# A change to a kernel

A Trainium2 kernel in raw Bass. Each change is traced through the code before it is run; then its result is given, and at the end why.

## The inputs

From the reference program:

~~~python
kernel_name = 'mk_vit_tower_d1_tok_img1024_r4_24adf9'
~~~

The reference program's inputs, by name, type and shape:

~~~text
x: float32 [64, 3, 96, 96]
L0_tok_cls_token: float32 [1, 1, 256]
L0_tok_cls_pos_embedding: float32 [1, 1, 256]
L0_tok_ln1_g: float32 [768]
L0_tok_ln1_b: float32 [768]
L0_tok_W: float32 [768, 256]
L0_tok_bias: float32 [256]
L0_tok_ln2_g: float32 [256]
L0_tok_ln2_b: float32 [256]
L0_attn_gamma: float32 [256]
L0_attn_w_qkv: float32 [256, 3072]
L0_attn_w_out: float32 [1024, 256]
L0_ffn_gate_w: float32 [16, 256]
L0_ffn_gate_b: float32 [16]
L0_ffn_We1: float32 [16, 256, 128]
L0_ffn_be1: float32 [16, 128]
L0_ffn_We2: float32 [16, 128, 256]
L0_ffn_be2: float32 [16, 256]
L0_ffn_We3: float32 [16, 256, 128]
L0_ffn_be3: float32 [16, 128]
L0_ffn_ws1: float32 [256, 256]
L0_ffn_bs1: float32 [256]
L0_ffn_ws2: float32 [256, 256]
L0_ffn_bs2: float32 [256]
L0_ffn_ws3: float32 [256, 256]
L0_ffn_bs3: float32 [256]
~~~

## The kernel

This version passes the check below. Parts that the changes do not touch are left out, as marked.

~~~python
from contextlib import ExitStack
import numpy as np
import concourse.bass as bass
from concourse import mybir
F32 = mybir.dt.float32
F16 = mybir.dt.float16
ALU = mybir.AluOpType
ACT = mybir.ActivationFunctionType
AX = mybir.AxisListType
B, C, IMG, PATCH = 64, 3, 96, 16
HP = IMG // PATCH
NPATCH = HP * HP
SEQ = NPATCH + 1
D = 256
PD = C * PATCH * PATCH
HEADS, DH = 16, 64
DI = HEADS * DH
E, INTER = 16, 128
NE = E + 2
P = 128
KD = D // P
KP = PD // P
KI = DI // P
GI = 3
PR = GI * NPATCH
R = GI * SEQ
TILES = -(-B // GI)
LAST_B0 = B - GI
G = TILES // 2
N2 = 2 * R
UNITS = 8
HU = HEADS // 4
assert TILES == 2 * G and 3 * (TILES - 1) > LAST_B0
EPS = 1e-5
WS = 64.0
# ... lines 36 to 40 left out
NB = (2 * MOST + E * (P - 1)) // P
STEPS = 6
KMAX = -(-MOST // P)
# ... lines 44 to 46 left out
def constants():
# ... lines 48 to 53 left out
    rows = np.zeros((P, D), np.float32)
    rows[:PR] = np.tile(pe, (GI, 1))
# ... lines 56 to 66 left out
    route = np.zeros((P, 256 + KMAX + NB + P + TILES), np.float32)
# ... lines 68 to 85 left out
def done(per, g, k):
    return per * g + (k + 1)
def build(nc, a, out):
    x = a["x"]
    ctx = ExitStack()
    with ctx:
        def sb(name, shape, dt=F32):
            return ctx.enter_context(nc.sbuf_tensor(name, shape, dt))
        def bank(name, shape, dt=F32):
            return ctx.enter_context(nc.psum_tensor(name, shape, dt))
        def sem(name):
            return ctx.enter_context(nc.semaphore(name))
        wtok = sb("wtok", [P, 2, KP, D], F16)
        wqkv = sb("wqkv", [P, 2, KD, 3 * DI], F16)
# ... lines 100 to 102 left out
        wgate = sb("wgate", [P, 2, KD, E], F16)
        ident = sb("ident", [P, P])
# ... lines 105 to 107 left out
        addrow = sb("addrow", [P, D])
        g2row = sb("g2row", [P, D])
        biasrow = sb("biasrow", [P, D])
        g1col = sb("g1col", [P, KP])
        b1col = sb("b1col", [P, KP])
        gamcol = sb("gamcol", [P, KD])
# ... lines 114 to 120 stand in the diff
        full = rtab[0:R, 256:256 + KMAX]
        iota_b = rtab[0:R, 256 + KMAX:256 + KMAX + NB]
        iota_s = rtab[0:R, 256 + KMAX + NB:256 + KMAX + NB + P]
        rowid = rtab[0:R, 256 + KMAX + NB + P:256 + KMAX + NB + P + TILES]
        tri = sb("tri", [P, 2, R], F16)
        power = sb("power", [P, 5])
        scrap = sb("scrap", [P, 15])
        hrows = sb("hrows", [P, TILES, D])
# ... lines 129 to 141 left out
        arena = sb("arena", [P, 4 * DI + 6 * HU * R + 4 * HU * R + 2 * KI * N2], F16)
# ... lines 143 to 151 left out
        addrow2, addrow3 = early[:, 0:D], early[:, D:2 * D]
        brow, onerow = early[0:1, 2 * D:3 * D], early[0:1, 3 * D:3 * D + R]
        b1wide = early[:, 4 * D:4 * D + KP * R].rearrange("p (k r) -> p k r", k=KP)
# ... lines 155 to 169 left out
        qkf = qk[:, :, :, :].rearrange("p a c n -> p (a c n)").bitcast(F32)
        TE = TILES * E
        def rt(k):
# ... lines 173 to 181 stand in the diff
        weights = sb("weights", [P, 2, TILES])
        slots = sb("slots", [P, TILES, 2], mybir.dt.int32)
# ... lines 184 to 187 left out
        hot_b = arena[0:R, 0:T2 * NB].rearrange("p (j b) -> p j b", j=T2)
        hot_s = arena[0:R, T2 * NB:T2 * (NB + P)].rearrange("p (j s) -> p j s", j=T2)
# ... lines 190 to 196 stand in the diff
        xrow = xin[:, :, :].rearrange("p t n -> p (t n)").rearrange("p (s d) -> p s d", s=STEPS)
        yrow = qkf[:, 0:STEPS * D].rearrange("p (s d) -> p s d", s=STEPS)
        bsilu = qkf[:, 1536:1792].rearrange("p (s n) -> p s n", s=2)
# ... lines 200 to 206 stand in the diff
        front_ps = bank("front", [P, 512])
        back_ps = bank("back", [P, 512])
        score_ps = [bank(f"score{k}", [P, 512]) for k in range(2)]
        pt_ps = bank("ptps", [P, 512])
        o_ps = bank("ops", [P, 512])
        const_in = sem("const_in")
        stage_in = [sem(f"stage_in{k}") for k in range(3)]
        w_hi, w_lo = sem("w_hi"), sem("w_lo")
        prep = sem("prep")
        bias_mm = sem("bias_mm")
        x_in = [sem(f"x_in{k}") for k in range(2)]
        proj_ready, proj_hi, proj_lo = sem("proj_ready"), sem("proj_hi"), sem("proj_lo")
        front_ready, front_hi, front_out = sem("front_ready"), sem("front_hi"), sem("front_out")
        back_ready, back_hi, back_out = sem("back_ready"), sem("back_hi"), sem("back_out")
        scores_ready, max_done, exp_done = sem("scores_ready"), sem("max_done"), sem("exp_done")
        rinv_done, probs_ready = sem("rinv_done"), sem("probs_ready")
        pt_ready, pt_hi, pt_lo = sem("pt_ready"), sem("pt_hi"), sem("pt_lo")
        pv_ready, ot_hi, ot_lo = sem("pv_ready"), sem("ot_hi"), sem("ot_lo")
        x_stats, x_moments, x_rstd, xhat_done = sem("x_stats"), sem("x_moments"), sem("x_rstd"), sem("xhat_done")
        y_stats, y_moments, y_rstd = sem("y_stats"), sem("y_moments"), sem("y_rstd")
        y_gain, h_done = sem("y_gain"), sem("h_done")
        h_stats, h_moments, h_scale, xn_done = sem("h_stats"), sem("h_moments"), sem("h_scale"), sem("xn_done")
# ... lines 229 to 236 stand in the diff
        rank_ready, ids_ready = sem("rank_ready"), sem("ids_ready")
        ids_copied, slots_copied = sem("ids_copied"), sem("slots_copied")
        row_in = [sem(f"row_in{k}") for k in range(STEPS)]
        row_turned, row_hi, row_lo = sem("row_turned"), sem("row_hi"), sem("row_lo")
        hid_ready, silu_done, gated_done, g_hi, g_lo = (sem(n) for n in ("hid_ready", "silu_done", "gated_done", "g_hi", "g_lo"))
        y_ready, y_out = sem("y_ready"), sem("y_out")
        y_stored = [sem(f"y_stored{k}") for k in range(STEPS)]
        pick_in = [sem(f"pick_in{k}") for k in range(8)]
        picked, summed = sem("picked"), sem("summed")
        rows_final = sem("rows_final")
        stored = sem("stored")
        def stage_at(slot, *shape):
            n = int(np.prod(shape))
            v = stage[:, slot * 1536:slot * 1536 + n]
            names = "abc"[:len(shape)]
            return v.rearrange(f"p ({' '.join(names)}) -> p {' '.join(names)}", **dict(zip(names, shape)))
        pieces = []
# ... lines 254 to 280 left out
        def landed(k):
            return stage_in[k % 3], 16 * sum(len(pieces[j][0]) for j in range(k % 3, k + 1, 3))
        block = ctx.enter_context(nc.Block())
        def experts_of(turn, engine, first, n):
            _, regs = nc.values_load_multi_w_load_instructions(
                blk_expert[0:1, bass.ds(STEPS * turn + first, n)], engines=[engine], min_val=0, max_val=E - 1,
                skip_runtime_bounds_check_because="the routing takes the minimum with E - 1")
# ... lines 288 to 311 stand in the diff
            const(maskr[:, :], a["c_maskr"])
            const(small[:, :], a["c_small"])
            const(rtab[:, :], a["c_route"])
# ... lines 315 to 321 left out
            const(gatest[:, :, :], a["L0_ffn_gate_w"].rearrange("(k p) e -> p k e", p=P))
            const(gbrow[0:R, :], a["L0_ffn_gate_b"].rearrange("(o e) -> o e", o=1).to_broadcast([R, E]))
            const(b13col[:, 0, 0:E], a["L0_ffn_be1"])
# ... lines 325 to 335 stand in the diff
                for dst, src in pieces[k][0]:
                    sp.dma_start(dst, src).then_inc(stage_in[k % 3], 16)
            with sp.Fori(4, 4 + 7 * (G - 2), 7) as turned:
                sp.wait_ge(const_in, 16)
                sp.wait_ge(front_ready, turned)
                g = (turned - 4) // 7 + 1
                load_x(2 * GI * g, 0)
                load_x(2 * GI * g + GI, 1)
# ... lines 344 to 349 stand in the diff
                for im in range(first, GI):
                    sp.dma_start(flat[bass.ds((b0 + im) * SEQ + 1, NPATCH), :],
                                 hrows[im * NPATCH:(im + 1) * NPATCH, tile, :]).then_inc(stored, 16)
                sp.dma_start(cls[bass.ds(b0 + first, GI - first), :], hrows[PR + first:R, tile, :]).then_inc(stored, 16)
            with sp.Fori(1, G) as ready:
                sp.wait_ge(const_in, 16)
                sp.wait_ge(rows_final, ready)
# ... lines 357 to 359 left out
            sp.wait_ge(rows_final, G)
            store(TILES - 2, 2 * GI * (G - 1))
            store(TILES - 1, LAST_B0, first=GI * (TILES - 1) - LAST_B0)
            sp.wait_ge(stored, 16 * ((1 + GI) * TILES - (GI * (TILES - 1) - LAST_B0)))
            assert n[0] == NCONST, n[0]
        @block.tensor
        def _(pe):
            def mm3(dst, lh, rh, first, last, **kw):
# ... lines 368 to 379 stand in the diff
                if not (isinstance(g, int) and g == 0 and s < 2):
                    pe.wait_ge(proj_lo, done(12, g, s - 2))
                if s >= 10 and not (isinstance(g, int) and g == 0):
# ... lines 383 to 398 left out
            def scores(g, u):
# ... lines 400 to 405 left out
                rows = slice(64 * par, 64 * par + 64)
# ... lines 407 to 435 left out
            def turn_pixels(g, t, part):
                pe.wait_ge(xhat_done, done(2, g, t))
                if not (isinstance(g, int) and g == 0 and t == 0 and part == 0):
                    pe.wait_ge(front_out, done(7, g, 2 * t + part - 1))
                for j in range(3):
                    k = 3 * part + j
                    ins = pe.transpose(front_ps[:, j * PR:(j + 1) * PR], xin[0:PR, t, k * P:(k + 1) * P], ident[0:PR, 0:PR])
                ins.then_inc(front_ready, 1)
            def embed(g, t):
                pe.wait_ge(front_out, done(7, g, 3 + t))
                for k in range(KP):
                    ins = mm3(front_ps[0:R, 0:D], (xt[:, t, 0, k, :], xt[:, t, 1, k, :]),
                              (wtok[:, 0, k, :], wtok[:, 1, k, :]), k == 0, k == KP - 1)
                ins.then_inc(front_ready, 1)
            def turn_rows(g):
                pe.wait_ge(xn_done, done(2, g, 1))
                pe.wait_ge(front_out, done(7, g, 5))
                for k in range(KD):
                    for t in range(2):
                        ins = pe.transpose(front_ps[:, k * N2 + t * R:k * N2 + (t + 1) * R],
                                           xn[0:R, t, k * P:(k + 1) * P], ident[0:R, 0:R])
                ins.then_inc(front_ready, 1)
# ... lines 458 to 466 left out
            def turn_xf(g):
                pe.wait_ge(xf_done, done(2, g, 1))
# ... lines 469 to 474 left out
            def gate(g):
                pe.wait_ge(back_out, done(5, g, 2))
                for t in range(2):
                    for k in range(KD):
                        cs = slice(t * R, (t + 1) * R)
# ... lines 480 to 492 stand in the diff
                for n in range(2):
                    ws = slice(n * INTER, (n + 1) * INTER)
# ... lines 495 to 507 left out
            def body(g, first, last):
# ... lines 509 to 545 left out
                for s in range(2, UNITS):
# ... lines 547 to 556 left out
                        project(g, 6 + s)
                    if s == 6 and not last:
# ... lines 559 to 570 stand in the diff
            body(G - 1, False, True)
            turn_probs(G - 1, 6)
# ... lines 573 to 582 left out
            pe.wait_ge(route, CHOSEN)
# ... lines 584 to 625 left out
            def blocks(b, first):
                ex = experts_of(b, mybir.EngineType.PE, 0, 3 + STEPS)
# ... lines 628 to 637 left out
            pe.wait_ge(route, ROUTED)
# ... lines 639 to 642 left out
            ex = experts_of(last, mybir.EngineType.PE, STEPS, 3)
            down(last, STEPS - 3, ex[0])
# ... lines 645 to 667 stand in the diff
                    act.wait_ge(prep, 3)
                for st, hi, _lo, scale in pieces[k][1]:
                    s = WS if scale is None else {"g1": g1col, "gam": gamcol}[scale[0]][:, scale[1]:scale[1] + 1]
                    ins = nc.scalar.activation(hi, st, ACT.Copy, scale=s)
                ins.then_inc(w_hi, 1)
            def pair_load(p):
# ... lines 674 to 676 left out
                for j in range(2):
                    for n, name in enumerate(("We1", "We3")):
                        src = a["L0_ffn_" + name][bass.ds(2 * p + j, 1), :, :].rearrange("e (c p) i -> p (e c) i", p=P)
                        act.dma_start(pair13[:, j, :, n * INTER:(n + 1) * INTER], src).then_inc(pair_in, 16)
# ... lines 681 to 686 left out
            def project_hi(g, s):
                act.wait_ge(proj_ready, done(12, g, s))
                if s < 8:
                    nc.scalar.activation(qk[:, 0, 2 * s:2 * s + 2, :],
                                         proj_ps[s % 2][:, 0:2 * N2].rearrange("p (a n) -> p a n", a=2),
                                         ACT.Copy, scale=QS if s < 4 else KS).then_inc(proj_hi, 1)
                else:
                    t, half = (s - 8) // 2, s % 2
                    nc.scalar.activation(vv[0:R, 0, t, half * 512:(half + 1) * 512], proj_ps[s % 2][0:R, :],
                                         ACT.Copy).then_inc(proj_hi, 1)
            def exps(g, u):
                act.wait_ge(max_done, done(8, g, u))
                for j in range(HU):
                    ins = nc.scalar.activation(probs[0:R, u % 3, j, :], score_ps[u % 2][0:R, j * R:(j + 1) * R], ACT.Exp,
                                               bias=negmax[0:R, u, j:j + 1],
                                               accum_out=rowsum[0:R, u, j:j + 1])
                ins.then_inc(exp_done, 1)
# ... lines 704 to 722 left out
            def xf_hi(g):
# ... lines 724 to 727 left out
                rows = xf_dram[bass.ds(g * N2, N2), :].rearrange("(t r) d -> r t d", t=2)
                act.dma_start(rows, xf[0:R, :, :]).then_inc(xf_stored, 16)
            def shared_tanh(g, j):
                act.wait_ge(sh_ready, done(2, g, j))
                nc.scalar.activation(sh_silu[:, j, :], proj_ps[j][:, 0:N2], ACT.Tanh, bias=shcol[:, 0, j:j + 1],
                                     scale=0.5 / WS).then_inc(sh_tanh, 1)
            def shared_hi(g, j):
                act.wait_ge(sh_gate_done, done(2, g, j))
                nc.scalar.activation(sh_gp[:, j, 0, :], sh_gated[:, j, :], ACT.Copy, scale=0.5 / WS).then_inc(sh_hi, 1)
            def body(g, first, last, pairs):
                if not first:
                    probs_hi(g - 1, 6)
                    attend_hi(g - 1, 2)
                project_hi(g, 0)
                if pairs:
                    pair_load(g - 1)
                if not first:
                    probs_hi(g - 1, 7)
                project_hi(g, 1)
                project_hi(g, 2)
                if not first:
# ... lines 749 to 754 stand in the diff
                if not last:
                    pixels_hi(g + 1, 0, 1)
                    pixels_hi(g + 1, 1, 0)
                project_hi(g, 7)
                if not last:
                    pixels_hi(g + 1, 1, 1)
                project_hi(g, 8)
                exps(g, 0)
                project_hi(g, 9)
                if not first:
                    xf_hi(g - 1)
                exps(g, 1)
                if pairs:
# ... lines 768 to 782 stand in the diff
            for t in range(2):
                for part in range(2):
                    pixels_hi(0, t, part)
# ... lines 786 to 795 stand in the diff
            body(G - 2, False, False, False)
            body(G - 1, False, True, False)
# ... lines 798 to 805 left out
            nc.scalar.activation(rt(1), rt(0), ACT.Exp).then_inc(route_exp, 1)
            for j in range(2):
                shared_hi(G - 1, j)
            def row_high(b, i):
                act.wait_ge(row_turned, STEPS * b + i + 1)
                nc.scalar.activation(xrt[:, i % 2, 0, :], score_ps[i % 2][:, 0:D], ACT.Copy).then_inc(row_hi, 1)
            def silus(b, i, ex):
                act.wait_ge(hid_ready, STEPS * b + i + 1)
                nc.scalar.activation(bsilu[:, i % 2, :], proj_ps[i % 2][:, 0:P], ACT.Silu,
                                     bias=b13col[:, 0, bass.ds(ex, 1)], scale=1.0 / WS).then_inc(silu_done, 1)
            def gated_hi(b, i):
                act.wait_ge(gated_done, STEPS * b + i + 1)
# ... lines 818 to 829 stand in the diff
            def blocks(b, first):
                ex = experts_of(b, mybir.EngineType.Activation, 2, STEPS)
                for i in range(STEPS):
                    row_high(b, i)
                    if i >= 1 or not first:
# ... lines 835 to 842 stand in the diff
            blocks(0, True)
            with act.Fori(1, NB // STEPS) as b:
                blocks(b, False)
# ... lines 846 to 865 stand in the diff
            V.memset(xt[:, :, :, :, PR:R], 0.0)
            V.memset(onerow[:, :], 1.0)
            V.memset(addrow3[:, :], 0.0)
            V.memset(power[:, 0:1], -0.5)
            V.memset(power[:, 1:2], 0.5)
            V.memset(power[:, 2:3], -1.0)
# ... lines 872 to 890 stand in the diff
                    s = WS if scale is None else {"g1": g1col, "gam": gamcol}[scale[0]][:, scale[1]:scale[1] + 1]
                    if len(st.shape) > 3:
                        merge = "p a b c -> p (a b c)"
                        st, hi, lo = st.rearrange(merge), hi.rearrange(merge), lo.rearrange(merge)
                    ins = V.scalar_tensor_tensor(lo, st, s, hi, ALU.mult, ALU.subtract)
                ins.then_inc(w_lo, 1)
            def pair_low(p):
# ... lines 898 to 901 left out
                V.scalar_tensor_tensor(w2[:, 1, es, :], pair2, WS, w2[:, 0, es, :], ALU.mult, ALU.subtract).then_inc(pair_lo, 1)
            def project_lo(g, s):
                dve.wait_ge(proj_hi, done(12, g, s))
                if s < 8:
                    dst = lambda n: qk[:, n, 2 * s:2 * s + 2, :]
                    V.scalar_tensor_tensor(dst(1), proj_ps[s % 2][:, 0:2 * N2].rearrange("p (a n) -> p a n", a=2),
                                           QS if s < 4 else KS, dst(0), ALU.mult, ALU.subtract).then_inc(proj_lo, 1)
# ... lines 909 to 924 left out
            def attend_lo(g, w):
                t, half = w // 2, w % 2
                dst = lambda n: ot[:, n, 4 * half:4 * half + 4, t * R:(t + 1) * R]
# ... lines 928 to 941 left out
            def pixels_lo(g, t, part):
                dve.wait_ge(front_hi, done(5, g, 2 * t + part))
                dst = lambda n: xt[:, t, n, 3 * part:3 * part + 3, 0:PR]
                V.tensor_tensor(dst(1), front_ps[:, 0:3 * PR].rearrange("p (k r) -> p k r", k=3), dst(0),
                                ALU.subtract).then_inc(front_out, 1)
# ... lines 947 to 999 left out
            def xf_lo(g):
                dve.wait_ge(back_hi, g + 1)
                V.tensor_tensor(xft[:, 1], back_ps[:, 0:KD * N2].rearrange("p (k n) -> p k n", k=KD),
                                xft[:, 0], ALU.subtract).then_inc(back_out, 1)
            def gate_out(g):
                dve.wait_ge(back_ready, done(5, g, 3))
                V.tensor_scalar(logits[0:R, bass.ds(2 * g, 2), :], back_ps[0:R, 0:2 * E].rearrange("p (t e) -> p t e", t=2),
                                1.0 / WS, None, ALU.mult).then_inc(back_out, 1)
            def shared_gate(g, j):
                step = 2 * (done(2, g, j) - 1)
                dve.wait_ge(sh_tanh, done(2, g, j))
                V.tensor_scalar(sh_silu[:, j, :], sh_silu[:, j, :], 1.0, None, ALU.add).then_inc(sh_step, 1)
                dve.wait_ge(sh_step, step + 1)
                V.scalar_tensor_tensor(sh_silu[:, j, :], proj_ps[j][:, 0:N2], shcol[:, 1, j:j + 1], sh_silu[:, j, :],
                                       ALU.add, ALU.mult).then_inc(sh_step, 1)
                dve.wait_ge(sh_step, step + 2)
                V.scalar_tensor_tensor(sh_gated[:, j, :], proj_ps[j][:, N2:2 * N2], b13col[:, 1, E + j:E + j + 1],
                                       sh_silu[:, j, :], ALU.add, ALU.mult).then_inc(sh_gate_done, 1)
            def shared_lo(g, j):
                dve.wait_ge(sh_hi, done(2, g, j))
                V.scalar_tensor_tensor(sh_gp[:, j, 1, :], sh_gated[:, j, :], 0.5 / WS, sh_gp[:, j, 0, :],
# ... lines 1021 to 1026 stand in the diff
            def body(g, first, last, pairs):
                if not first:
                    row_inv(g - 1, 7)
# ... lines 1030 to 1035 left out
                if not last:
                    pixel_stats(g + 1, 0)
                project_lo(g, 2)
# ... lines 1039 to 1050 stand in the diff
                    residual(g - 1, 0)
                if not last:
                    pixels_lo(g + 1, 0, 0)
# ... lines 1054 to 1079 left out
                for s in range(2, UNITS):
# ... lines 1081 to 1104 left out
                        if not last:
                            rows_lo(g + 1)
                    if s == 7 and not first:
# ... lines 1108 to 1122 stand in the diff
            weights_lo(2)
            token_rows(0)
            token_moments(0)
            weights_lo(3)
            for t in range(2):
# ... lines 1128 to 1139 stand in the diff
            body(G - 1, False, True, False)
            row_inv(G - 1, 7)
# ... lines 1142 to 1152 left out
            def then(ins):
                step[0] += 1
                ins.then_inc(route, 1)
                dve.wait_ge(route, step[0])
# ... lines 1157 to 1193 left out
            for m, i, pick in ((m1, i1, rt(6)), (m2, i2, rt(7))):
                then(V.tensor_reduce(m, rt(3), AX.X, ALU.max))
                then(V.tensor_tensor(rt(4), rt(3), wide(m), ALU.is_equal))
                then(V.scalar_tensor_tensor(rt(5), rt(4), -float(E), iota, ALU.mult, ALU.add))
                then(V.tensor_reduce(i, rt(5), AX.X, ALU.min))
# ... lines 1199 to 1206 stand in the diff
                shared_gate(G - 1, j)
            def over(v, n):
                return v.unsqueeze(2).to_broadcast([R, T2, n])
# ... lines 1210 to 1257 left out
            def row_low(b, i):
                dve.wait_ge(row_hi, STEPS * b + i + 1)
                V.tensor_tensor(xrt[:, i % 2, 1, :], score_ps[i % 2][:, 0:D], xrt[:, i % 2, 0, :],
                                ALU.subtract).then_inc(row_lo, 1)
            def gate_up(b, i, ex):
                dve.wait_ge(silu_done, STEPS * b + i + 1)
                if not (isinstance(b, int) and b == 0 and i < 3):
                    dve.wait_ge(g_lo, STEPS * b + i - 2)
                V.scalar_tensor_tensor(bgated[:, i % 3, :], proj_ps[i % 2][:, P:2 * P], b13col[:, 1, bass.ds(ex, 1)],
                                       bsilu[:, i % 2, :], ALU.add, ALU.mult).then_inc(gated_done, 1)
            def gated_lo(b, i):
# ... lines 1269 to 1300 stand in the diff
                        dve.wait_ge(pick_in[k], 8 * (g + 2 - half))
                        h = hrows[0:R, 2 * g + t, :]
                        ins = V.scalar_tensor_tensor(h, ypick[0:R, k, :], weights[0:R, c, bass.ds(2 * g + t, 1)], h,
# ... lines 1304 to 1306 left out
                V.memset(scrap[:, 14:15], 0.0).then_inc(rows_final, 1)
            combine(0, 0)
            with dve.Fori(0, G // 2) as n:
                combine(2 * n + 1, 1)
                combine(2 * n + 2, 0)
# ... lines 1312 to 1317 stand in the diff
                                ALU.mult).then_inc(probs_ready, 1)
            def pw(n, k):
                return power[0:n, k:k + 1].to_broadcast([n, 2])
            def pixel_rstd(g):
                pool.wait_ge(x_moments, done(2, g, 1))
                Q.tensor_tensor(xrs[0:PR, :, 0], xmv[0:PR, :, 1], pw(PR, 3), ALU.add).then_inc(px, 1)
                pool.wait_ge(px, g + 1)
                Q.tensor_tensor(xrs[0:PR, :, 1], xrs[0:PR, :, 0], pw(PR, 0), ALU.pow).then_inc(x_rstd, 1)
            def token_rstd(g):
                pool.wait_ge(y_moments, done(2, g, 1))
                Q.tensor_tensor(yrs[0:R, :, 0], ymv[0:R, :, 1], pw(R, 3), ALU.add).then_inc(py, 1)
                pool.wait_ge(py, 2 * g + 1)
                Q.tensor_tensor(yrs[0:R, :, 1], yrs[0:R, :, 0], pw(R, 0), ALU.pow).then_inc(py, 1)
                pool.wait_ge(py, 2 * g + 2)
                Q.tensor_tensor(yrs[0:R, :, 2], yrs[0:R, :, 1], small[0:R, 0:1].to_broadcast([R, 2]), ALU.mult).then_inc(y_rstd, 1)
            def row_scale(g):
# ... lines 1334 to 1337 left out
                Q.tensor_tensor(s[2], var, pw(R, 1), ALU.pow).then_inc(ph, 1)
                pool.wait_ge(ph, 5 * g + 1)
                Q.tensor_tensor(s[1], s[0], pw(R, 0), ALU.pow).then_inc(ph, 1)
                pool.wait_ge(ph, 5 * g + 2)
                Q.tensor_tensor(s[3], s[2], s[1], ALU.mult).then_inc(ph, 1)
                pool.wait_ge(ph, 5 * g + 3)
                Q.tensor_tensor(s[6], s[1], pw(R, 4), ALU.mult)
                Q.tensor_scalar(s[4], s[3], float(D) ** 0.5, 1e-12, ALU.mult, ALU.max).then_inc(ph, 1)
                pool.wait_ge(ph, 5 * g + 4)
                Q.tensor_tensor(s[5], s[4], pw(R, 2), ALU.pow).then_inc(ph, 1)
                pool.wait_ge(ph, 5 * g + 5)
                Q.tensor_tensor(s[7], s[6], s[5], ALU.mult).then_inc(h_scale, 1)
            def last_rstd(g):
                pool.wait_ge(f_moments, done(2, g, 1))
# ... lines 1352 to 1357 stand in the diff
                if not last:
                    pixel_rstd(g + 1)
                if not first:
                    last_rstd(g - 1)
                for u in range(UNITS - 1):
                    normalise(g, u)
                    if not last:
                        if u == 0:
# ... lines 1366 to 1373 stand in the diff
            with pool.Fori(1, G - 1) as g:
                body(g, False, False)
# ... lines 1376 to 1383 stand in the diff
                    hold(0)
                now = ids_now[:, half * STEPS:(half + 1) * STEPS]
                Q.tensor_copy(now, ids[:, bass.ds(STEPS * b, STEPS)]).then_inc(ids_copied, 1)
                pool.wait_ge(ids_copied, b + 1)
                hold(1)
                for i in range(STEPS):
# ... lines 1390 to 1392 left out
                    Q.indirect_dma_start(xrow[:, i, :], None, xf_dram,
                                         bass.IndirectOffsetOnAxis(now[:, i:i + 1], 0)).then_inc(row_in[i], 16)
            pool.wait_ge(xf_stored, 16 * G)
            pool.wait_ge(route, ROUTED)
# ... lines 1397 to 1440 left out
~~~

## The check

Each version is built for the chip and then run in the instruction-level simulator with its race detector on. The run must end, and the outputs must be finite and agree with the reference within bounds. A version can fail by a data race, a semaphore race, a deadlock, NaN or inf, wrong values, a read of memory that it has not written, or a refusal by the build. The simulator fills memory that was never written with NaN and refuses most reads of bytes that still belong to an earlier tile. The race detector takes semaphore waits and drains, with what follows from them, as order. Queue order serves between TensorE's matmuls and transposes, except in the row-tile case below; on another engine it does not order a compute instruction's write after an earlier compute instruction's read, whatever the distance. It also counts as data races, when nothing orders them, two engines on one PSUM bank and 32-partition quadrant, reads included; two matmuls from different row tiles of one tiling mode into one bank and quadrant; and two Pool instructions in which different Q7 cores both read or both write the same 16 partitions, the cores being counted from each operand's start partition. A wait on an engine's compute instruction covers its earlier compute instructions. Most reads of SBUF or PSUM bytes last written under another tensor's name are refused, padding included.

## Change 1, to the kernel above

~~~diff
--- before.py
+++ after.py
@@ -114,7 +114,7 @@
         gatest = sb("gatest", [P, KD, E])
         gbrow = sb("gbrow", [P, E])
         b13col = sb("b13col", [P, 2, NE])
-        be2row = sb("be2row", [NE, D])
+        bs2row = sb("bs2row", [P, D])
         shcol = sb("shcol", [P, 2, 2])
         rtab = sb("rtab", [P, 256 + KMAX + NB + P + TILES])
         before = rtab[0:R, 0:256].rearrange("p (a b) -> p a b", a=E)
@@ -173,9 +173,6 @@
             return qkf[0:R, k * TE:(k + 1) * TE].rearrange("p (t e) -> p t e", t=TILES)
         def rg(k):
             return qkf[0:R, 8 * TE + k * TILES * 4:8 * TE + (k + 1) * TILES * 4].rearrange("p (t g) -> p t g", t=TILES)
-        comb = sb("comb", [P, TILES, NE])
-        combt = sb("combt", [NE, N2])
-        comb_now = sb("comb_now", [P, 2, NE])
         sc8 = sb("sc8", [P, 8, TILES])
         T2 = 2 * TILES
         picks = qkf[0:R, 6 * TE:8 * TE].rearrange("p (j e) -> p j e", j=T2)
@@ -190,7 +187,7 @@
         free = arena[0:R, T2 * (NB + P):].bitcast(F32)
         prod = free[:, 0:2 * TE].rearrange("p (j e) -> p j e", j=T2)
         past = free[:, 2 * TE:2 * TE + T2 * (KMAX - 1)].rearrange("p (j k) -> p j k", j=T2)
-        held = sb("held", [P, 3 + STEPS])
+        held = sb("held", [P, 13])
         chosen = sb("chosen", [P, TE], F16)
         per_e = sb("per_e", [P, 3, E])
         place = sb("place", [P, 6, T2])
@@ -200,7 +197,8 @@
         bgated = qkf[:, 1792:2176].rearrange("p (s n) -> p s n", s=3)
         bgp = qkf[:, 2176:2560].bitcast(F16).rearrange("p (s a n) -> p s a n", s=3, a=2)
         xrt = qkf[:, 2560:3072].bitcast(F16).rearrange("p (s a n) -> p s a n", s=2, a=2)
-        ypick = arena[:, 0:16 * D].bitcast(F32).rearrange("p (s d) -> p s d", s=8)
+        ypick = qkf[:, 0:8 * D].rearrange("p (s d) -> p s d", s=8)
+        be2 = wqkv[:, :, :, :].rearrange("p a k n -> p (a k n)")[:, 0:2 * E * D].bitcast(F32).rearrange("p (e d) -> p e d", e=E)
         xf_dram = nc.dram_tensor("xf_rows", (MOST, D), F32, kind="Internal").ap()
         y_dram = nc.dram_tensor("y_rows", (NB * P, D), F32, kind="Internal").ap()
         proj_ps = [bank(f"proj{k}", [P, 512]) for k in range(2)]
@@ -229,8 +227,7 @@
         f_stats, f_moments, f_rstd, xf_done = sem("f_stats"), sem("f_moments"), sem("f_rstd"), sem("xf_done")
         px, py, ph, pf = sem("px_step"), sem("py_step"), sem("ph_step"), sem("pf_step")
         route, route_exp_in, route_exp = sem("route"), sem("route_exp_in"), sem("route_exp")
-        comb_now_in = sem("comb_now_in")
-        combt_ready, combt_out, be2_ready, be2_added = sem("combt_ready"), sem("combt_out"), sem("be2_ready"), sem("be2_added")
+        bs2_added, be2_in = sem("bs2_added"), sem("be2_in")
         pair_in, pair_hi, pair_lo = sem("pair_in"), sem("pair_hi"), sem("pair_lo")
         sh_ready, sh_tanh, sh_step, sh_gate_done, sh_hi, sh_lo = (sem("sh_" + n) for n in ("ready", "tanh", "step", "gate", "hi", "lo"))
         xf_stored = sem("xf_stored")
@@ -288,24 +285,22 @@
             return regs
         def behind(turn, i, back):
             return (turn, i - back) if i >= back else (turn - 1, STEPS + i - back)
-        CHOSEN, PLACED, ROUTED = 38, 55, 59
+        CHOSEN, PLACED, ROUTED = 37, 54, 58
         PREP = 9
-        NCONST = 23
+        NCONST = 22
         @block.sync
         def _(sp):
             n = [0]
             def const(dst, src):
                 n[0] += 1
                 sp.dma_start(dst, src, allow_slow_non_contiguous=True).then_inc(const_in, 16)
-            const(g1col[:, :], a["L0_tok_ln1_g"])
-            const(b1col[:, :], a["L0_tok_ln1_b"])
-            const(gamcol[:, :], a["L0_attn_gamma"])
             def load_x(b0, t):
                 sp.dma_start(xin[0:PR, t, :], x[bass.ds(b0 * NPATCH, PR), :]).then_inc(x_in[t], 16)
             load_x(0, 0)
             load_x(GI, 1)
-            for dst, src in pieces[0][0]:
-                sp.dma_start(dst, src).then_inc(stage_in[0], 16)
+            const(g1col[:, :], a["L0_tok_ln1_g"])
+            const(b1col[:, :], a["L0_tok_ln1_b"])
+            const(gamcol[:, :], a["L0_attn_gamma"])
             sp.wait_ge(prep, 1)
             const(ident[:, :], a["c_ident"])
             const(maskl[:, :], a["c_maskl"])
@@ -325,11 +320,7 @@
             const(b13col[:, 1, 0:E], a["L0_ffn_be3"])
             const(b13col[:, 0, E:NE], a["L0_ffn_bs1"])
             const(b13col[:, 1, E:NE], a["L0_ffn_bs3"])
-            const(be2row[0:E, :], a["L0_ffn_be2"])
-            const(be2row[E:E + 1, :], a["L0_ffn_bs2"].rearrange("(o d) -> o d", o=1))
-            for k in (1, 2):
-                for dst, src in pieces[k][0]:
-                    sp.dma_start(dst, src).then_inc(stage_in[k], 16)
+            const(bs2row[0:R, :], a["L0_ffn_bs2"].rearrange("(o d) -> o d", o=1).to_broadcast([R, D]))
             for k in range(3, len(pieces)):
                 sp.wait_ge(w_lo, k - 2)
                 sp.wait_ge(w_hi, k - 2)
@@ -344,6 +335,8 @@
             sp.wait_ge(front_ready, done(7, G - 2, 3))
             load_x(2 * GI * (G - 1), 0)
             load_x(LAST_B0, 1)
+            sp.wait_ge(route, 1)
+            sp.dma_start(be2, a["L0_ffn_be2"].unsqueeze(0).to_broadcast([P, E, D])).then_inc(be2_in, 16)
             flat = out.rearrange("b s d -> (b s) d")
             cls = out[:, 0, :]
             def store(tile, b0, first=0):
@@ -368,12 +361,12 @@
                 pe.matmul(dst, lh[0], rh[0], start=first, stop=False, **kw)
                 pe.matmul(dst, lh[0], rh[1], start=False, stop=False, **kw)
                 return pe.matmul(dst, lh[1], rh[0], start=False, stop=last, **kw)
-            pe.wait_ge(prep, 4)
-            pe.wait_ge(*landed(0))
-            v0 = stage_at(0, KP, D)
-            for k in range(KP):
-                pe.matmul(back_ps[0:R, 0:D], b1wide[:, k, :], v0[:, k, :], start=k == 0, stop=False)
-            pe.matmul(back_ps[0:R, 0:D], onerow[:, :], brow[:, :], start=False, stop=True).then_inc(bias_mm, 1)
+            def bias_row():
+                pe.wait_ge(*landed(0))
+                v0 = stage_at(0, KP, D)
+                for k in range(KP):
+                    pe.matmul(back_ps[0:R, 0:D], b1wide[:, k, :], v0[:, k, :], start=k == 0, stop=False)
+                pe.matmul(back_ps[0:R, 0:D], onerow[:, :], brow[:, :], start=False, stop=True).then_inc(bias_mm, 1)
             def project(g, s):
                 if s == 0:
                     pe.wait_ge(front_out, done(7, g, 6))
@@ -480,13 +473,6 @@
                         ins = mm3(back_ps[0:R, t * E:(t + 1) * E], (xft[:, 0, k, cs], xft[:, 1, k, cs]),
                                   (wgate[:, 0, k, :], wgate[:, 1, k, :]), k == 0, k == KD - 1)
                 ins.then_inc(back_ready, 1)
-            def front(g):
-                for t in range(2):
-                    turn_pixels(g, t, 0)
-                    turn_pixels(g, t, 1)
-                embed(g, 0)
-                embed(g, 1)
-                turn_rows(g)
             def shared_hidden(g, j):
                 if j == 0:
                     pe.wait_ge(back_out, done(5, g, 2))
@@ -559,12 +545,19 @@
                         turn_rows(g + 1)
                     if s == 7 and not first:
                         shared_down(g - 1)
-            pe.wait_ge(prep, PREP)
+            pe.wait_ge(prep, PREP - 1)
+            for t in range(2):
+                for part in range(2):
+                    turn_pixels(0, t, part)
+            bias_row()
             pe.wait_ge(w_lo, 1)
-            front(0)
+            embed(0, 0)
+            embed(0, 1)
+            turn_rows(0)
+            pe.wait_ge(w_lo, 5)
+            body(0, True, False)
             pe.wait_ge(w_lo, len(pieces))
             pe.wait_ge(prep, PREP + 1)
-            body(0, True, False)
             with pe.Fori(1, G - 2) as g:
                 body(g, False, False)
             body(G - 2, False, False)
@@ -645,23 +638,11 @@
             hidden(last, STEPS - 1, ex[2])
             down(last, STEPS - 2, ex[1])
             down(last, STEPS - 1, ex[2])
-            def last_bias(g, first):
-                pe.wait_ge(comb_now_in, g + 1)
-                if not first:
-                    pe.wait_ge(be2_added, g)
-                for t in range(2):
-                    ins = pe.transpose(pt_ps[0:NE, t * R:(t + 1) * R], comb_now[0:R, t, :], ident[0:R, 0:R])
-                ins.then_inc(combt_ready, 1)
-                pe.wait_ge(combt_out, g + 1)
-                for t in range(2):
-                    ins = pe.matmul(o_ps[0:R, t * D:(t + 1) * D], combt[:, t * R:(t + 1) * R], be2row[:, :],
-                                    start=True, stop=True)
-                ins.then_inc(be2_ready, 1)
-            last_bias(0, True)
-            with pe.Fori(1, G) as g:
-                last_bias(g, False)
         @block.scalar
         def _(act):
+            for k in range(3):
+                for dst, src in pieces[k][0]:
+                    act.dma_start(dst, src).then_inc(stage_in[k], 16)
             def weights_hi(k):
                 act.wait_ge(*landed(k))
                 if k == 0:
@@ -749,6 +730,10 @@
                     attend_hi(g - 1, 3)
                 for s in range(3, 6):
                     project_hi(g, s)
+                    if first:
+                        weights_hi(s + 2)
+                if first:
+                    nc.scalar.activation(wgate[:, 0], gatest[:, :, :], ACT.Copy, scale=WS).then_inc(w_hi, 1)
                 if not last:
                     pixels_hi(g + 1, 0, 0)
                 project_hi(g, 6)
@@ -768,15 +753,15 @@
                     pair_high(g - 1)
                 for s in range(2, UNITS):
                     probs_hi(g, s - 2)
-                    exps(g, s)
+                    if s in (5, 6):
+                        project_hi(g, 5 + s)
                     if s in (4, 6):
                         attend_hi(g, s // 2 - 2)
+                    exps(g, s)
                     if s in (2, 3) and not first:
                         shared_tanh(g - 1, s - 2)
                     if s in (4, 5) and not first:
                         shared_hi(g - 1, s - 4)
-                    if s in (5, 6):
-                        project_hi(g, 5 + s)
                     if s == 6 and not last:
                         rows_hi(g + 1)
             weights_hi(0)
@@ -786,10 +771,6 @@
             for k in range(1, 5):
                 weights_hi(k)
             rows_hi(0)
-            for k in range(5, len(pieces)):
-                weights_hi(k)
-            act.wait_ge(prep, 5)
-            nc.scalar.activation(wgate[:, 0], gatest[:, :, :], ACT.Copy, scale=WS).then_inc(w_hi, 1)
             body(0, True, False, False)
             with act.Fori(1, G - 2) as g:
                 body(g, False, False, True)
@@ -818,12 +799,6 @@
                 if not (isinstance(b, int) and b == 0 and i < 3):
                     act.wait_ge(y_ready, STEPS * b + i - 2)
                 nc.scalar.activation(bgp[:, i % 3, 0, :], bgated[:, i % 3, :], ACT.Copy).then_inc(g_hi, 1)
-            def rows_out(b, i):
-                act.wait_ge(y_ready, STEPS * b + i + 1)
-                if not (isinstance(b, int) and b == 0):
-                    act.wait_ge(y_stored[i], 16 * b)
-                nc.scalar.activation(yrow[:, i, :], (front_ps, back_ps)[i % 2][:, 0:D], ACT.Copy,
-                                     scale=1.0 / (WS * WS)).then_inc(y_out, 1)
             def store_rows(b, i):
                 act.wait_ge(y_out, STEPS * b + i + 1)
                 act.dma_start(y_dram[bass.ds((STEPS * b + i) * P, P), :], yrow[:, i, :]).then_inc(y_stored[i], 16)
@@ -835,8 +810,6 @@
                         silus(*behind(b, i, 1), ex[i])
                     if i >= 2 or not first:
                         gated_hi(*behind(b, i, 2))
-                    if i >= 3 or not first:
-                        rows_out(*behind(b, i, 3))
                     if i >= 4 or not first:
                         store_rows(*behind(b, i, 4))
             act.wait_ge(route, ROUTED)
@@ -846,20 +819,11 @@
             end = NB // STEPS
             ex = experts_of(end, mybir.EngineType.Activation, 2, 1)
             gated_hi(*behind(end, 0, 2))
-            rows_out(*behind(end, 0, 3))
             store_rows(*behind(end, 0, 4))
             silus(*behind(end, 0, 1), ex[0])
             gated_hi(*behind(end, 0, 1))
-            store_rows(*behind(end, 0, 3))
-            for back in (2, 1):
-                rows_out(*behind(end, 0, back))
+            for back in (3, 2, 1):
                 store_rows(*behind(end, 0, back))
-            def last_bias(g):
-                act.wait_ge(combt_ready, g + 1)
-                nc.scalar.activation(combt[:, :], pt_ps[0:NE, 0:N2], ACT.Copy).then_inc(combt_out, 1)
-            last_bias(0)
-            with act.Fori(1, G) as g:
-                last_bias(g)
         @block.vector
         def _(dve):
             V = nc.vector
@@ -872,19 +836,7 @@
             V.memset(power[:, 3:4], EPS)
             V.memset(power[:, 4:5], float(D) ** 0.5)
             V.memset(blk_expert[:, 0:3], 0)
-            V.memset(be2row[:, :], 0.0).then_inc(prep, 1)
-            dve.wait_ge(const_in, 16 * NCONST)
-            V.tensor_scalar(gamcol[:, :], gamcol[:, :], 1.0, WS, ALU.add, ALU.mult).then_inc(prep, 1)
-            V.tensor_scalar(g1col[:, :], g1col[:, :], WS, None, ALU.mult).then_inc(prep, 1)
-            V.tensor_copy(b1wide[:, :, :], b1col[:, :].unsqueeze(2).to_broadcast([P, KP, R])).then_inc(prep, 1)
-            V.tensor_scalar(b13col[:, 1, :], b13col[:, 1, :], WS, None, ALU.mult).then_inc(prep, 1)
-            V.tensor_tensor(addrow[0:R, :], addrow[0:R, :], addrow2[0:R, :], ALU.add).then_inc(prep, 1)
-            dve.wait_ge(prep, 6)
-            V.tensor_tensor(addrow[0:R, :], addrow[0:R, :], addrow3[0:R, :], ALU.add).then_inc(prep, 1)
-            V.tensor_scalar(shcol[:, 0, :], b13col[:, 0, E:NE], 0.5, None, ALU.mult)
-            V.tensor_scalar(shcol[:, 1, :], b13col[:, 0, E:NE], WS, None, ALU.mult).then_inc(prep, 1)
-            dve.wait_ge(bias_mm, 1)
-            V.tensor_copy(biasrow[0:R, :], back_ps[0:R, 0:D]).then_inc(prep, 1)
+            V.memset(scrap[:, :], 0.0).then_inc(prep, 1)
             def weights_lo(k):
                 dve.wait_ge(w_hi, k + 1)
                 for st, hi, lo, scale in pieces[k][1]:
@@ -1021,6 +973,7 @@
                                        ALU.mult, ALU.subtract).then_inc(sh_lo, 1)
             def shared_add(g):
                 rows = hrows[0:R, bass.ds(2 * g, 2), :]
+                dve.wait_ge(bs2_added, g + 1)
                 dve.wait_ge(back_ready, done(5, g, 4))
                 V.scalar_tensor_tensor(rows, back_ps[0:R, 0:2 * D].rearrange("p (t d) -> p t d", t=2),
                                        1.0 / (WS * WS), rows, ALU.mult, ALU.add).then_inc(back_out, 1)
@@ -1039,12 +992,21 @@
                 if not first:
                     attend_lo(g - 1, 3)
                 project_lo(g, 3)
+                if first:
+                    weights_lo(5)
                 if not last:
                     pixel_stats(g + 1, 1)
                 project_lo(g, 4)
+                if first:
+                    weights_lo(6)
                 if not last:
                     pixel_norm(g + 1, 0)
                 project_lo(g, 5)
+                if first:
+                    weights_lo(7)
+                    dve.wait_ge(w_hi, len(pieces) + 1)
+                    V.scalar_tensor_tensor(wgate[:, 1], gatest[:, :, :], WS, wgate[:, 0], ALU.mult,
+                                           ALU.subtract).then_inc(prep, 1)
                 if not last:
                     pixel_norm(g + 1, 1)
                 if not first:
@@ -1108,15 +1070,29 @@
                         if pairs:
                             pair_low(g - 1)
                         shared_add(g - 1)
-            weights_lo(0)
             for t in range(2):
                 pixel_stats(0, t)
             for t in range(2):
                 pixel_norm(0, t)
-            for t in range(2):
-                for part in range(2):
-                    pixels_lo(0, t, part)
+            dve.wait_ge(const_in, 16 * NCONST)
+            V.tensor_scalar(gamcol[:, :], gamcol[:, :], 1.0, WS, ALU.add, ALU.mult).then_inc(prep, 1)
+            V.tensor_scalar(g1col[:, :], g1col[:, :], WS, None, ALU.mult).then_inc(prep, 1)
+            V.tensor_copy(b1wide[:, :, :], b1col[:, :].unsqueeze(2).to_broadcast([P, KP, R])).then_inc(prep, 1)
+            V.tensor_scalar(b13col[:, 1, :], b13col[:, 1, :], WS, None, ALU.mult).then_inc(prep, 1)
+            V.tensor_tensor(addrow[0:R, :], addrow[0:R, :], addrow2[0:R, :], ALU.add).then_inc(prep, 1)
+            dve.wait_ge(prep, 6)
+            V.tensor_tensor(addrow[0:R, :], addrow[0:R, :], addrow3[0:R, :], ALU.add).then_inc(prep, 1)
+            V.tensor_scalar(shcol[:, 0, :], b13col[:, 0, E:NE], 0.5, None, ALU.mult)
+            V.tensor_scalar(shcol[:, 1, :], b13col[:, 0, E:NE], WS, None, ALU.mult).then_inc(prep, 1)
+            pixels_lo(0, 0, 0)
+            pixels_lo(0, 0, 1)
+            weights_lo(0)
+            pixels_lo(0, 1, 0)
+            pixels_lo(0, 1, 1)
             weights_lo(1)
+            dve.wait_ge(bias_mm, 1)
+            V.tensor_copy(biasrow[0:R, :], back_ps[0:R, 0:D]).then_inc(prep, 1)
+            dve.wait_ge(prep, PREP)
             for t in range(2):
                 embed_out(0, t)
                 embed_moments(0, t)
@@ -1128,12 +1104,8 @@
                 norm_rows(0, t)
             weights_lo(4)
             rows_lo(0)
-            for k in range(5, len(pieces)):
-                weights_lo(k)
-            dve.wait_ge(w_hi, len(pieces) + 1)
-            V.scalar_tensor_tensor(wgate[:, 1], gatest[:, :, :], WS, wgate[:, 0], ALU.mult, ALU.subtract).then_inc(prep, 1)
+            body(0, True, False, False)
             dve.wait_ge(w_lo, len(pieces))
-            body(0, True, False, False)
             with dve.Fori(1, G - 2) as g:
                 body(g, False, False, True)
             body(G - 2, False, False, False)
@@ -1199,8 +1171,6 @@
                 then(V.tensor_tensor(pick, rt(5), wide(i), ALU.is_equal))
                 then(V.scalar_tensor_tensor(rt(3), pick, -3.0 * OUT, rt(3), ALU.mult, ALU.add))
             then(V.tensor_tensor(rt(4), rt(6), rt(7), ALU.add))
-            V.memset(comb[:, :, E:NE], 1.0)
-            then(V.tensor_tensor(comb[0:R, :, 0:E], rt(4), rt(1), ALU.mult))
             then(V.tensor_copy(chosen[0:R, :], qkf[0:R, 4 * TE:5 * TE]))
             assert step[0] == CHOSEN, step[0]
             for j in range(2):
@@ -1269,32 +1239,38 @@
                 dve.wait_ge(g_hi, STEPS * b + i + 1)
                 V.tensor_tensor(bgp[:, i % 3, 1, :], bgated[:, i % 3, :], bgp[:, i % 3, 0, :],
                                 ALU.subtract).then_inc(g_lo, 1)
+            def rows_out(b, i, ex):
+                dve.wait_ge(y_ready, STEPS * b + i + 1)
+                if not (isinstance(b, int) and b == 0):
+                    dve.wait_ge(y_stored[i], 16 * b)
+                V.scalar_tensor_tensor(yrow[:, i, :], (front_ps, back_ps)[i % 2][:, 0:D], 1.0 / (WS * WS),
+                                       be2[:, bass.ds(ex, 1), :].rearrange("p a d -> p (a d)"),
+                                       ALU.mult, ALU.add).then_inc(y_out, 1)
             def blocks(b, first):
-                ex = experts_of(b, mybir.EngineType.DVE, 2, STEPS)
+                ex = experts_of(b, mybir.EngineType.DVE, 0, STEPS + 2)
                 for i in range(STEPS):
                     row_low(b, i)
                     if i >= 1 or not first:
-                        gate_up(*behind(b, i, 1), ex[i])
+                        gate_up(*behind(b, i, 1), ex[i + 2])
                     if i >= 2 or not first:
                         gated_lo(*behind(b, i, 2))
+                    if i >= 3 or not first:
+                        rows_out(*behind(b, i, 3), ex[i])
+            dve.wait_ge(be2_in, 16)
             blocks(0, True)
             with dve.Fori(1, NB // STEPS) as b:
                 blocks(b, False)
             end = NB // STEPS
-            ex = experts_of(end, mybir.EngineType.DVE, 2, 1)
+            ex = experts_of(end, mybir.EngineType.DVE, 0, 3)
             gated_lo(*behind(end, 0, 2))
-            gate_up(*behind(end, 0, 1), ex[0])
+            rows_out(*behind(end, 0, 3), ex[0])
+            gate_up(*behind(end, 0, 1), ex[2])
             gated_lo(*behind(end, 0, 1))
+            for back in (2, 1):
+                rows_out(*behind(end, 0, back), ex[3 - back])
             def combine(g, half):
-                V.tensor_copy(comb_now[0:R, :, :], comb[0:R, bass.ds(2 * g, 2), :]).then_inc(comb_now_in, 1)
-                dve.wait_ge(be2_ready, g + 1)
-                rows = hrows[0:R, bass.ds(2 * g, 2), :]
-                V.tensor_tensor(rows, o_ps[0:R, 0:2 * D].rearrange("p (t d) -> p t d", t=2), rows,
-                                ALU.add).then_inc(be2_added, 1)
                 for c in range(2):
-                    if c == 0:
-                        dve.wait_ge(be2_added, g + 1)
-                    else:
+                    if c == 1:
                         dve.wait_ge(summed, 2 * g + 1)
                     for t in range(2):
                         k = 4 * half + 2 * t + c
@@ -1312,6 +1288,8 @@
         @block.gpsimd
         def _(pool):
             Q = nc.gpsimd
+            def hold(n):
+                Q.tensor_tensor(held[:, n:n + 1], power[:, 3:4], power[:, 3:4], ALU.mult)
             def normalise(g, u):
                 pool.wait_ge(rinv_done, done(8, g, u))
                 Q.tensor_tensor(probs[0:R, u % 3], probs[0:R, u % 3], rinv[0:R, u, :].unsqueeze(2).to_broadcast([R, HU, R]),
@@ -1352,6 +1330,11 @@
                 Q.tensor_tensor(frs[0:R, :, 0], fmv[0:R, :, 1], pw(R, 3), ALU.add).then_inc(pf, 1)
                 pool.wait_ge(pf, g + 1)
                 Q.tensor_tensor(frs[0:R, :, 1], frs[0:R, :, 0], pw(R, 0), ALU.pow).then_inc(f_rstd, 1)
+            def add_bs2(g):
+                pool.wait_ge(xf_done, done(2, g, 1))
+                hold(12)
+                rows = hrows[0:R, bass.ds(2 * g, 2), :]
+                Q.tensor_tensor(rows, rows, bs2row[0:R, :].unsqueeze(1).to_broadcast([R, 2, D]), ALU.add).then_inc(bs2_added, 1)
             def body(g, first, last):
                 if not first:
                     normalise(g - 1, 7)
@@ -1366,8 +1349,11 @@
                             token_rstd(g + 1)
                         if u == 2:
                             row_scale(g + 1)
+                    if u == 4 and not first:
+                        add_bs2(g - 1)
+            pool.wait_ge(prep, 1)
+            pixel_rstd(0)
             pool.wait_ge(prep, 7)
-            pixel_rstd(0)
             token_rstd(0)
             row_scale(0)
             body(0, True, False)
@@ -1376,8 +1362,7 @@
             body(G - 1, False, True)
             normalise(G - 1, 7)
             last_rstd(G - 1)
-            def hold(n):
-                Q.tensor_tensor(held[:, n:n + 1], power[:, 3:4], power[:, 3:4], ALU.mult)
+            add_bs2(G - 1)
             def fetch(b, half, first):
                 if not first:
                     pool.wait_ge(row_turned, STEPS * (b - 1) + 1)
~~~

### Trace

1. Hunks in order.
- `be2row` goes; `bs2row` [P, D] comes.
- `comb`, `combt`, `comb_now` go; `held` widens to 13 columns.
- `ypick` moves from `arena` to `qkf[:, 0:8 * D]`; `be2` is a float32 view of `wqkv`.
- Semaphores `comb_now_in`, `combt_*`, `be2_*` go; `bs2_added` and `be2_in` come.
- CHOSEN, PLACED, ROUTED each drop by one; NCONST becomes 22.
- SP: x loads come first, the loads of pieces 0 to 2 leave, and a `be2` load is added after `route` 1.
- PE: the bias product becomes `bias_row()`, run after the four `turn_pixels`; `body(0)` starts at `w_lo` 5; `last_bias` goes.
- ACT: it issues pieces 0 to 2; pieces 5 to 7 and `wgate` move into `body(0)`; `project_hi` moves ahead of `exps`; `rows_out` and `last_bias` go.
- DVE: the prep work moves behind the pixel norm; `weights_lo(0)` sits between the pixel halves; `rows_out` moves here; `combine` loses its bias part.
- Pool: `hold` moves up, `add_bs2` is new, `pixel_rstd(0)` waits for `prep` 1.

2. Constants. `be2row` had two `const` calls and `bs2row` has one, so 23 becomes 22. One `then` (the `comb` product) left, so 38, 55, 59 become 37, 54, 58. The counts agree.

3. `prep` values. DVE now counts: scrap memset 1, `gamcol` 2, `g1col` 3, `b1wide` 4, `b13col` 5, `addrow` 6 and 7, `shcol` 8, `biasrow` 9, `wgate` 10. ACT's `weights_hi(0)` needs 3, for `g1col`. PE waits for `PREP - 1` = 8, which includes `b1wide`. Pool needs 1 for `power`, and the power memsets stand ahead of the incrementing scrap memset on DVE. The numbers are consistent.

4. Is there a start-up deadlock? SP loads x, waits for `prep` 1, then issues the constants. DVE runs `pixel_stats`; Pool runs `pixel_rstd(0)`; DVE runs `pixel_norm`, then waits for 16 * 22. After `prep` 8 the PE starts `turn_pixels(0, 0, 0)`. ACT does `weights_hi(0)` after `prep` 3, then `pixels_hi`. DVE does `pixels_lo(0, 0, 0)`, `pixels_lo(0, 0, 1)`, then `weights_lo(0)`, which needs `w_hi` 1. Everything up to there can move.

5. The bias product reads raw staged weights: `v0 = stage_at(0, KP, D)`, which is `stage[:, 0:1536]` with KP = 6 and D = 256. It guards its start by `pe.wait_ge(*landed(0))`. Who writes those bytes next? The slots rotate by three: `stage_in[k % 3]`, and the SP loop starts at 3 because 0, 1 and 2 are loaded up front. Piece 3 therefore reuses slot 0. The exact destinations are in left-out lines, but the `% 3` semaphores, the three initial loads and the `k - 2` waits all describe slot `k % 3`.

6. What holds piece 3 back? The printed lines are `sp.wait_ge(w_lo, k - 2)` and `sp.wait_ge(w_hi, k - 2)`, so `w_lo` ≥ 1 and `w_hi` ≥ 1, followed directly by the `dma_start` loop. There is no wait on `bias_mm` there. Before the change DVE executed `dve.wait_ge(bias_mm, 1)` and the `biasrow` copy ahead of `weights_lo(0)`, so `w_lo` = 1 implied that the PE had finished reading slot 0.

7. The new DVE order is `weights_lo(0)`, `pixels_lo(0, 1, 0)`, `pixels_lo(0, 1, 1)`, `weights_lo(1)`, and only then `dve.wait_ge(bias_mm, 1)`. So `w_lo` = 1 no longer implies `bias_mm`. Could the PE still be earlier by another path? `bias_row()` stands behind `turn_pixels(0, 1, 1)`, which waits `front_out` ≥ done(7, 0, 2) = 3. The third increment is `pixels_lo(0, 1, 0)`, after `weights_lo(0)` on DVE. The PE thus reads slot 0 after the point at which SP is released.

8. Does another wait on SP separate them? SP waits for `prep` 1 once, and for `w_hi` 1, which ACT gives in `weights_hi(0)` ahead of any `pixels_hi`. Neither depends on `bias_mm`. The DMA of piece 3 into slot 0 and the matmul reads of `v0` have no order in either direction: SP's load does not wait for the PE, and `landed(0)` asks only for piece 0's count. That is a write against a read of one SBUF range, on every schedule.

9. Values would suffer also: piece 3 holds other weights, so `biasrow` could be built on them. A DMA takes about two microseconds fixed, by the Trainium skill's DMA page, while the PE still needs two pixel transposes, an ACT copy and a DVE subtract for each; so the overlap is real in time as well. The race is nevertheless reported by order, not by the outcome.

10. Remaining places, in brief. `body(0)` at `w_lo` 5 has `wtok` and, by sizes, four QKV pieces; pieces 5 to 7 are awaited after it by `pe.wait_ge(w_lo, len(pieces))`. Which piece holds which weight is left out. `back_ps` after `bias_row` is drained by DVE before `embed_out`, so later PE use follows `xn_done`.

11. `be2` takes 8192 of `wqkv`'s 12288 fp16 elements per partition, and fits. `rows_out` has one PSUM input and one SBUF input on VectorE, with a 4-byte SBUF output, which is legal. Index `ex[i]` reads `blk_expert[6b + i]`, which the three leading zeros shift to block 6b + i − 3, as needed.

12. `add_bs2` waits for `xf_done`, and `shared_add` waits for `bs2_added` g + 1. `ypick` over `yrow` depends on left-out Pool waits and cannot be judged here. It would come much later than the staging conflict.

13. Weighing. The first fault met is the SP load of piece 3 into staging slot 0, against the PE's read in `bias_row`; the lost order came from moving `weights_lo(0)` ahead of the `bias_mm` wait. It occurs at start-up and on every schedule. The build has no visible reason to refuse. The forecast is a reported data race.

Verdict before the run: it fails with a data race (chance of passing: 4 in 100).

### Result

The version failed with a data race.

~~~text
RaceCondition: Single-core race (core 0)
READ(hrows) without proper synchronization with prior op WRITE(hrows) that updates stage_in0 to 32, but this READ only waited on stage_in0 >= 16. The prior op is SDMA packets on HWDGE queue of SP (qSPDynamicHW) engines 0,1,2,3,4,5,6,7,8,9,10,11,12,13,14,15 (#24 on engine 0).
Prior Instruction I-79 :  SP DMACopy wait:S[w_hi]>=1 out=[dt.float32@hrows_set+1024:[[5632, 128], [1, 1536]]] in=[dt.float32@in_L0_attn_w_qkv_dram_set+393216:[[3072, 128], [1, 1536]]] queue=qSPDynamicHW mode=Copy oob_is_err=True cce_op=AluOpType.bypass single_packet=False ant_dge_precooked=True  update:S[stage_in0]+=16
Current Instruction I-304 :  PE Matmult wait:S[stage_in0]>=16 out=[dt.float32@back_set:[[512, 111], [1, 256]]] in=[dt.float32@hrows_set+1024:[[5632, 128], [1, 256]], dt.float32@arena_set+5292:[[6044, 128], [1, 111]]] start_tensor_calc=True stop_tensor_calc=False tile_size=(128, 128) tile_position=(0, 0) 
~~~

## Trying a fix

Steps 5 to 8 found it. I-304 is the first `v0` matmul of `bias_row`, waiting for `stage_in0` at 16; I-79 is SP's piece 3 load into slot 0, behind `w_lo` 1 and `w_hi` 1, raising it to 32. SP needs `bias_mm` 1, which leaves the new DVE order standing.

~~~diff
--- before.py
+++ after.py
@@ -322,4 +322,5 @@
             const(b13col[:, 1, E:NE], a["L0_ffn_bs3"])
             const(bs2row[0:R, :], a["L0_ffn_bs2"].rearrange("(o d) -> o d", o=1).to_broadcast([R, D]))
+            sp.wait_ge(bias_mm, 1)
             for k in range(3, len(pieces)):
                 sp.wait_ge(w_lo, k - 2)
~~~

`bias_mm` 1 follows every read of `v0` and the PE's wait for `stage_in0`, so both the load and its increment come after them. No deadlock is visible: x, constants and pieces 0 to 2 are issued before the wait, and the product needs nothing later from SP. No count changes. The remaining risk is a fault hidden so far, chiefly in the new places of `ypick` and `be2`, whose other users are partly left out. Chance of passing: 77 in 100.

The patched version passed the check.

The run confirms that SP's wait closes the race and hides no second fault that the check finds; the patched version was not run on a chip. The patch cures the fault. What it gives up is that piece 3's load, and piece 4's behind it on SP, can no longer start before the bias product has ended.

The forecast's "x, constants and pieces 0 to 2 are issued before the wait" holds for the pieces by another path than SP's program order: ACT issues them ahead of its first wait, and `bias_mm` 1 needs pixel copies that ACT makes later, so they are issued before SP's wait can pass. By the code (not run), moving `weights_lo(0)` and `weights_lo(1)`, in that order, behind DVE's `bias_mm` wait would serve too, but takes back that reordering. Moving `weights_lo(0)` alone would not: `weights_lo(1)` would then raise `w_lo` to 1 and release piece 3's load too early.

## Why change 1 failed

The deciding rule, from the code and the check, is that a load into a reused slot must be ordered after every earlier compute instruction's read of it, whichever engine reads, by a wait of its own, through other waits or by a drain. Before the change DVE's program order protected these lines: its `bias_mm` wait stood ahead of `weights_lo(0)`. The patch's wait is sufficient because `bias_mm` rises on the last bias matmul, and the Trainium skill's TensorE page says matmuls complete in program order.

A chip could be harmed as well (not run): nothing orders the DMA with the matmul, and `biasrow` could be built from QKV weights.

The trace in hindsight. The forecast was right, for the right cause. Steps 6 and 7 decided it.

Step 9 is false in "the PE still needs two pixel transposes, an ACT copy and a DVE subtract for each". `turn_pixels(0, 1, 0)` needs `front_out` ≥ 2, met before `weights_lo(0)`. After it the code forces only one DVE subtract, `pixels_lo(0, 1, 0)`, and one `turn_pixels`, as `bias_row` waits for no later subtract. Its "so the overlap is real in time" was therefore not shown.

Step 4 is inexact in "waits for `prep` 1, then issues the constants": the loads of `g1col`, `b1col` and `gamcol` stand ahead of that wait. The finding does not rest on it. Step 5's slot reuse rested on left-out lines; the message confirms it. Step 10's piece sizes were partly a guess. Step 12's open `ypick` doubt is met only by the simulator pass of the patched version, in which those lines are unchanged.

To carry over. When start-up work is reordered around a staging buffer that is reloaded, list every reader of each slot and check that the reload is still ordered after each one, directly or through other waits or drains; a semaphore that covered a reader only through another engine's program order stops doing so once that order changes.
